# A change to a kernel

A Trainium2 kernel in raw Bass. Each change is traced through the code before it is run; then its result is given, and at the end why.

## The inputs

From the reference program:

~~~python
kernel_name = 'mk_perceiver_d1_seqx_r4_b1d950'
~~~

The reference program's inputs, by name, type and shape:

~~~text
x: float32 [64, 32, 256]
ctx_1024: float32 [64, 257, 256]
L0_xattn_Wq: float32 [256, 256]
L0_xattn_bq: float32 [256]
L0_xattn_Wk: float32 [256, 256]
L0_xattn_bk: float32 [256]
L0_xattn_Wv: float32 [256, 256]
L0_xattn_bv: float32 [256]
L0_xattn_Wo: float32 [256, 256]
L0_xattn_bo: float32 [256]
L0_attn_norm_w: float32 [256]
L0_attn_in_proj_w: float32 [256, 5152]
L0_attn_conv_w: float32 [3072, 4]
L0_attn_conv_b: float32 [3072]
L0_attn_dt_bias: float32 [32]
L0_attn_A_log: float32 [32]
L0_attn_D: float32 [32]
L0_attn_gate_norm_w: float32 [2048]
L0_attn_out_proj_w: float32 [2048, 256]
L0_ffn_W1: float32 [1024, 256]
L0_ffn_b1: float32 [1024]
L0_ffn_W2: float32 [256, 1024]
L0_ffn_b2: float32 [256]
~~~

## The kernel

This version passes the check below. Parts that the changes do not touch are left out, as marked.

~~~python
from contextlib import ExitStack
import numpy as np
import concourse.bass as bass
from concourse import mybir
F32 = mybir.dt.float32
BF16 = mybir.dt.bfloat16
F32R = mybir.dt.float32r
ALU = mybir.AluOpType
ACT = mybir.ActivationFunctionType
AX = mybir.AxisListType
ds = bass.ds
P = 128
B, L, D = 64, 32, 256
S = 257
NH, HD = 16, 16
T = B * L
NT = T // P
BT = P // L
DC = D // P
KC = 2
SW = S + 1
# ... lines 22 to 24 left out
MH, MP = 32, 64
MG, MN = 8, 64
HPG = MH // MG
TAPS = 4
D_IN = MH * MP
CONV = D_IN + 2 * MG * MN
D_PROJ = D_IN + CONV + MH
CH = D_IN // P
CB = MG * MN // P
CC = CONV // P
# ... lines 35 to 37 left out
LOG_FLOOR = -200.0
QSCALE = float(HD) ** -0.5
FH = 4 * D
FC = FH // P
QB = 127.0
Q_EPS = 1e-5
ROUND = 1.5 * 2.0 ** 23
PASSES = ((0, 0), (1, 0), (0, 1))
def high_part(eng, out, x):
    return eng.tensor_copy(out.bitcast(F32R), x)
def low_part(eng, out, x, high):
    return eng.tensor_tensor(out.bitcast(F32R), x, high, ALU.subtract)
def wait(eng, sem, value):
    if not (isinstance(value, int) and value <= 0):
        eng.wait_ge(sem, value)
class Shared:
    def __init__(self, nc, ctx):
        def sb(name, shape, dt=F32):
            return ctx.enter_context(nc.sbuf_tensor(name, shape, dt))
        self.ident = sb("ident", [P, P])
        self.later = sb("later", [P, P])
# ... lines 59 to 65 stand in the diff
        self.conv_w = sb("conv_w", [P, CC, TAPS])
        self.conv_b = sb("conv_b", [P, CC])
        self.dskip = sb("dskip", [P, CH])
        self.dt_b = sb("dt_b", [P, MH])
# ... lines 70 to 77 stand in the diff
    n = 0
# ... lines 79 to 83 left out
    def select(t, pattern, base, mult, op=ALU.is_ge, fill=0.0):
# ... lines 85 to 88 left out
    later = sh.later[:, :].rearrange("p (b s) -> p b s", b=BT)
# ... lines 90 to 107 left out
        self.eng, self.sem, self.per = eng, sem, per
    def begin(self, u, before=0):
# ... lines 110 to 113 left out
    def settled(self, back=0):
        self.eng.wait_ge(self.sem, self.base + self.n - back)
    def end(self):
        assert self.n == self.per, (self.n, self.per)
def query_phase(nc, a, sh, at):
    NL = 4
    TL = NT // NL
    with ExitStack() as ctx:
        def sb(name, shape, dt=F32):
            return ctx.enter_context(nc.sbuf_tensor(name, shape, dt))
        def sem(name):
            return ctx.enter_context(nc.semaphore(name))
# ... lines 126 to 137 left out
        bqs = sb("bqs", [P, DC])
# ... lines 139 to 141 left out
        w1 = sb("w1", [P, FC, D])
# ... lines 143 to 148 stand in the diff
        wscale = sb("wscale", [P, 2])
        wrecip = sb("wrecip", [P, 2])
        pW = [ctx.enter_context(nc.psum_tensor(f"q_pW{i}", [P, 1024], BF16)) for i in range(2)]
        pS = ctx.enter_context(nc.psum_tensor("q_pS", [P, 512], F32))
        pT = ctx.enter_context(nc.psum_tensor("q_pT", [P, 2, 512], F32))
        pQ = ctx.enter_context(nc.psum_tensor("q_pQ", [P, 2, 512], F32))
        pV = ctx.enter_context(nc.psum_tensor("q_pV", [P, 512], F32))
        made, made_dve, in_w, in_bo, in_tail, in_v = (
            sem(n) for n in ("made", "made_dve", "in_w", "in_bo", "in_tail", "in_v"))
        in_x = [sem(f"in_x{i}") for i in range(NL)]
        stats_ok, mv_ok, var_ok, std_ok, rstd_ok, xn_ok, xnT_ps, xnT_ok, q_ps, q_ok, x_ok = (
            sem(n) for n in ("stats_ok", "mv_ok", "var_ok", "std_ok", "rstd_ok", "xn_ok", "xnT_ps", "xnT_ok",
# ... lines 161 to 167 stand in the diff
        x_rows = a["x"].rearrange("(t b) l d -> (b l) t d", b=BT)
        with nc.Block() as block:
            @block.sync
            def _(sp):
                for i in range(NL):
                    sp.dma_start(sh.x[:, i * TL:(i + 1) * TL, :], x_rows[:, i * TL:(i + 1) * TL, :]
                                 ).then_inc(in_x[i], 16)
                sp.dma_start(wq[:], a["wq"].rearrange("(c p) n -> p c n", p=P)).then_inc(in_w, 16)
                sp.dma_start(bq[:], a["bq"].rearrange("(c p) -> p c", p=P), allow_slow_non_contiguous=True).then_inc(in_w, 16)
                sp.dma_start(bo[:], a["bo"].partition_broadcast(P)).then_inc(in_bo, 16)
                sp.dma_start(w1[:], a["w1"].rearrange("(j p) n -> p j n", p=P)).then_inc(in_ffn, 16)
                sp.dma_start(w2[:], a["w2"].rearrange("(c p) n -> p c n", p=P)).then_inc(in_ffn, 16)
                sp.dma_start(tail_rows[:], a["ctx"][:, S - 1, :]).then_inc(in_tail, 16)
                sp.dma_start(wk[:], a["wk"].rearrange("(c p) n -> p c n", p=P)).then_inc(in_v, 16)
                sp.dma_start(wv[:], a["wv"].rearrange("(c p) n -> p c n", p=P)).then_inc(in_v, 16)
                sp.dma_start(at.wo[:], a["wo"].rearrange("(c p) n -> p c n", p=P)).then_inc(in_v, 16)
                sp.dma_start(at.bk[:], a["bk"].rearrange("(c p) -> p c", p=P), allow_slow_non_contiguous=True).then_inc(in_v, 16)
# ... lines 185 to 191 stand in the diff
                pool.memset(ones[:, :], 1.0).then_inc(ones_ok, 1)
                pool.wait_ge(in_bo, 16)
                for i in range(NL):
                    pool.wait_ge(xn_ok, (i + 1) * TL)
# ... lines 196 to 201 stand in the diff
                act.activation(bqs[:], bq[:], ACT.Copy, scale=QSCALE).then_inc(bqs_ok, 1)
# ... lines 203 to 205 left out
                def tokens_t(t, b):
                    act.wait_ge(xnT_ps, t + 1)
                    act.activation(xnT[:, b], pT[:, b, 0:D].rearrange("p (c n) -> p c n", c=DC),
                                   ACT.Copy).then_inc(xnT_ok, 1)
# ... lines 210 to 217 stand in the diff
                        tokens_t(2 * i + b + 1, 1 - b)
# ... lines 219 to 223 left out
                act.activation(tailT[:], pV[:, 0:DC * B].rearrange("p (c b) -> p c b", c=DC),
                               ACT.Copy).then_inc(tailT_ok, 1)
# ... lines 226 to 234 stand in the diff
                for t in range(NT):
                    if t % TL == 0:
# ... lines 237 to 345 left out
class Attention:
# ... lines 347 to 353 stand in the diff
        self.bk = sb("bk", [P, DC])
        self.bv = sb("bv", [P, D])
        self.tailT = sb("tailT", [P, 2, DC, B])
        self.qmask = sb("qmask", [P, 8])
# ... lines 358 to 360 left out
def attention_phase(nc, a, sh, at):
    with ExitStack() as ctx:
        def sb(name, shape, dt=F32):
            return ctx.enter_context(nc.sbuf_tensor(name, shape, dt))
        def ps(name):
            return ctx.enter_context(nc.psum_tensor(name, [P, 512], F32))
        def sem(name):
            return ctx.enter_context(nc.semaphore(name))
        NBUF = 4
        rows = sb("ctx_rows", [P, NBUF, KC * D])
# ... lines 371 to 378 stand in the diff
        rinv = sb("rinv", [P, 2, NG])
# ... lines 380 to 385 left out
        pX = [ps(f"a_pX{i}") for i in range(3)]
        pS = [ps(f"a_pS{i}") for i in range(2)]
# ... lines 388 to 390 left out
        in_rows = [sem(f"in_rows{i}") for i in range(NBUF)]
        in_vtb = [sem(f"in_vtb{i}") for i in range(NBUF)]
# ... lines 393 to 399 stand in the diff
        stats_ok = sem("a_stats_ok")
        (qbd_ok, tailpv_ok, omr_ok) = (sem("a_" + n) for n in ("qbd_ok", "tailpv_ok", "omr_ok"))
# ... lines 402 to 412 left out
        with nc.Block() as block:
            @block.sync
            def _(sp):
                def load(k, i):
                    sp.dma_start(rows[:, i, :], ctx_rows[ds(k, 1), :, :].rearrange("a p n -> p (a n)")
                                 ).then_inc(in_rows[i], 16)
                    sp.dma_start(vtb[:, i, :], at.vtail_dram[ds(k, 1), :].rearrange("a n -> (a n)")
# ... lines 420 to 426 stand in the diff
                    sp.dma_start(sh.gate_w[:], a["gate_w"].rearrange("(j p) -> p j", p=P)).then_inc(sh.in_p, 16)
                    sp.dma_start(sh.conv_w[:], a["conv_w"].rearrange("(j p) k -> p j k", p=P)).then_inc(sh.in_p, 16)
# ... lines 429 to 435 left out
                with sp.Fori(1, B // NBUF) as t:
                    for i in range(NBUF):
                        sp.wait_ge(ctxT_ps, t * NBUF + i - NBUF + 1)
                        sp.wait_ge(tailpv_ok, t * NBUF + i - NBUF + 1)
                        load(t * NBUF + i, i)
# ... lines 441 to 452 stand in the diff
                             ).then_inc(low_ok, 1)
# ... lines 454 to 464 left out
                def step(k, j, t):
                    if not isinstance(k, int) or k > 0:
                        tail_and_mask(k - 1, (j - 1) % 2, (j - 1) % NBUF)
                    if not (isinstance(k, int) and k == B - 1):
# ... lines 469 to 482 stand in the diff
                    act.activation(ctx_in[:, i, :, :], pX[0][:, :].rearrange("p (c s) -> p c s", c=DC), ACT.Copy
                                   ).then_inc(ctxT_ok, 1)
                def step(k, j, t):
                    more = not (isinstance(k, int) and k == B - 1)
# ... lines 487 to 502 left out
            def _(dve):
# ... lines 504 to 550 left out
                def step(k, j, t):
# ... lines 552 to 578 left out
                    if j == 2 and (not isinstance(t, int) or t > 0):
# ... lines 580 to 585 stand in the diff
                def last():
# ... lines 587 to 599 left out
            def _(pe):
# ... lines 601 to 632 left out
                def scores(k, i, g):
                    if g == 0:
# ... lines 635 to 642 stand in the diff
                    for g in range(2):
# ... lines 644 to 666 left out
                def project(k):
                    pe.wait_ge(oT_ok, k + 1)
                    for c in range(DC):
                        ins = pe.matmul(pY[:, D:2 * D], oT[:, c, :], at.wo[:, c, :],
                                        start=(c == 0), stop=(c == DC - 1))
                    ins.then_inc(y_ps, 1)
                def step(k, j, t):
# ... lines 674 to 699 left out
                    if j == 1 and (not isinstance(t, int) or t > 0):
                        project(k - 2)
# ... lines 702 to 708 stand in the diff
                values(0, 0)
# ... lines 710 to 719 left out
def mamba_phase(nc, a, sh):
    NU = NT // 2
    W2 = 2 * P
    with ExitStack() as ctx:
        def sb(name, shape, dt=F32):
            return ctx.enter_context(nc.sbuf_tensor(name, shape, dt))
        def sem(name):
            return ctx.enter_context(nc.semaphore("m_" + name))
        norm_w, gate_w, conv_w, conv_b, dskip, dt_b, a_log = (
            sh.norm_w, sh.gate_w, sh.conv_w, sh.conv_b, sh.dskip, sh.dt_b, sh.a_log)
# ... lines 730 to 735 stand in the diff
        vv = sb("m_vv", [P, 2, NT])
# ... lines 737 to 744 stand in the diff
        dtr = sb("dtr", [P, 2, MH])
        dtz = sb("dtz", [P, 2, MH])
        dtz2 = sb("dtz2", [P, 2, MH])
# ... lines 748 to 762 stand in the diff
        gr = sb("gr", [P, 2, MG])
        xt = sb("xt", [P, 2, 2, W2])
# ... lines 765 to 767 left out
        pA = ctx.enter_context(nc.psum_tensor("m_pA", [P, 512], F32))
        pC = [ctx.enter_context(nc.psum_tensor(f"m_pC{i}", [P, 512], F32)) for i in range(2)]
        pZ = ctx.enter_context(nc.psum_tensor("m_pZ", [P, 512], F32))
        pM = ctx.enter_context(nc.psum_tensor("m_pM", [P, 1024], F32))
        pT = [ctx.enter_context(nc.psum_tensor(f"m_pT{i}", [P, 512], F32)) for i in range(2)]
# ... lines 773 to 779 stand in the diff
        (sd_ok, xrT_ok, dtu_ok, dec_e, tap0_ok, silu_ok, z_ok, xt_ok, sq_ok, gsd_ok) = (
            sem(n) for n in ("sd_ok", "xrT_ok", "dtu_ok", "dec_e", "tap0_ok", "silu_ok", "z_ok", "xt_ok",
                             "sq_ok", "gsd_ok"))
        (r_ok, dec_ok, wp_ok, gate_ok, s2_ok) = (sem(n) for n in ("r_ok", "dec_ok", "wp_ok", "gate_ok", "s2_ok"))
        (xrT_ps, dt_ps, m_ps, conv_ps, z_ps, g_ps, xt_ps, y_ps, ss_ps, o_ps) = (
            sem(n) for n in ("xrT_ps", "dt_ps", "m_ps", "conv_ps", "z_ps", "g_ps", "xt_ps", "y_ps", "ss_ps",
                             "o_ps"))
        FREE = 1
        NPAR = 7 + 1
# ... lines 789 to 795 stand in the diff
# ... lines 796 to 803 left out
        def passes(body):
            def run(eng):
                with eng.Fori(0, NU - 1) as u:
                    body(u, True)
# ... lines 808 to 813 stand in the diff
                pool.memset(onecol[:, :], 0.0).then_inc(one_ok, 1)
                pool.wait_ge(one_ok, 2)
# ... lines 816 to 821 stand in the diff
# ... lines 822 to 824 left out
                def gate(u, g):
                    pool.wait_ge(yadd_ok, FREE + 2 * (MG * u + g + 1))
                    pool.wait_ge(z_ok, FREE + MG * u + g + 1)
                    z = sz[:, 2 * g:2 * g + 2, :]
                    pool.tensor_tensor(z, gg[:, g % 2, :, :], z, ALU.mult).then_inc(gate_ok, 1)
                def pair_sum(u, g):
                    pool.wait_ge(sq_ok, MG * u + g + 1)
# ... lines 832 to 847 stand in the diff
                        pool.tensor_tensor(d, d, dt[:, q, :].unsqueeze(2).broadcast_to((P, MH, L)),
# ... lines 849 to 861 left out
# ... lines 862 to 867 stand in the diff
                def tap0(u, s):
                    act.wait_ge(conv_ps, NCP * u + s + 1)
                    if s == 0:
                        wait(act, g_ps, 2 * u)
                    if s == AHEAD:
                        act.wait_ge(yadd_ok, FREE + 2 * MG * u)
                    for i in range(2):
                        j = 2 * pair(s) + i
                        act.activation(conv_out(j), pC[s % 2][:, i * W2:(i + 1) * W2], ACT.Identity,
                                       bias=conv_b[:, j:j + 1], scale=conv_w[:, j, TAPS - 1:TAPS]
                                       ).then_inc(tap0_ok, 1)
# ... lines 879 to 889 left out
                def silu_z(u, g):
                    act.wait_ge(z_ps, MG * u + g + 1)
                    act.activation(sz[:, 2 * g:2 * g + 2, :].rearrange("p j n -> p (j n)"), pZ[:, :],
                                   ACT.Silu).then_inc(z_ok, 1)
# ... lines 894 to 901 stand in the diff
                def dec_exp(u, q):
                    act.wait_ge(m_ps, 2 * u + q + 1)
# ... lines 904 to 918 left out
                def body(u, more):
                    tap0(u, AHEAD)
                    dec_exp(u, 0)
# ... lines 922 to 930 stand in the diff
                    silu(u, AHEAD + 1)
# ... lines 932 to 960 left out
                    if more:
                        tap0(u + 1, 3)
# ... lines 963 to 970 stand in the diff
            @block.vector
            def _(dve):
                own_ = Chain(dve, own, OWN)
                ts, tt, stt = dve.tensor_scalar, dve.tensor_tensor, dve.scalar_tensor_tensor
# ... lines 975 to 981 stand in the diff
                own_(ts(vv[:, 0, :], mv[:, :, 1], LN_EPS, None, ALU.add))
# ... lines 983 to 1000 left out
                def norms(u):
                    for q in range(2):
                        own_(ts(h[:, q, :], sh.x[:, ds(2 * u + q, 1), :].rearrange("p a d -> p (a d)"),
# ... lines 1004 to 1013 stand in the diff
                            dt_b[:, :].unsqueeze(1).broadcast_to((P, 2, MH)), ALU.add))
                    own_.settled()
                    stt(dtn[:], dtx[:], -1.0, dtx[:], ALU.mult, ALU.min).then_inc(nabs_ok, 1)
                def dt_series(u):
# ... lines 1018 to 1040 left out
                    own_(ts(dtz[:], dtr[:], LOG_FLOOR, None, ALU.max))
# ... lines 1042 to 1052 stand in the diff
                        for i in range(2):
# ... lines 1054 to 1101 left out
                def body(u, more):
                    own_.begin(u, before=ahead)
                    taps(u, AHEAD)
                    taps(u, AHEAD + 1)
# ... lines 1106 to 1111 stand in the diff
                    group_weights(u, 0)
                    taps(u, AHEAD + 3)
                    group_weights(u, 1)
                    for k in range(4, MG):
# ... lines 1116 to 1123 stand in the diff
                    group_weights(u, 7)
# ... lines 1125 to 1166 left out
            def _(pe):
                pe.wait_ge(sh.in_w, 32)
                def project(out, col):
                    for c in range(DC):
                        ins = pe.matmul(out, sh.w_in[:, c, col:col + P], xrT[:, c, :],
                                        start=(c == 0), stop=(c == DC - 1))
                    return ins
# ... lines 1174 to 1197 stand in the diff
                        pe.wait_ge(silu_ok, NCP * u + AHEAD)
# ... lines 1199 to 1201 left out
                    tok = slice(q * P, (q + 1) * P)
# ... lines 1203 to 1255 left out
                def head_t(u):
                    pe.wait_ge(xr_ok, 2 * u + 2)
                    if not isinstance(u, int):
                        pe.wait_ge(gv_ok, FREE + u - 1)
# ... lines 1260 to 1273 stand in the diff
                    gate(u, 0)
                    decays(u, 0)
# ... lines 1276 to 1287 stand in the diff
                        gate(u, k - 1)
# ... lines 1289 to 1317 left out
                for s in range(AHEAD):
# ... lines 1319 to 1325 stand in the diff
        def sb(name, shape, dt=F32):
            return ctx.enter_context(nc.sbuf_tensor("f_" + name, shape, dt))
        def pt(name, shape, dt=F32):
# ... lines 1329 to 1334 stand in the diff
        var = sb("var", [P, NT])
# ... lines 1336 to 1345 left out
        xr2 = sb("xr2", [P, 2])
        xk2 = sb("xk2", [P, 2])
# ... lines 1348 to 1351 left out
        ge = sb("ge", [P, 2, FH])
        q2a = sb("q2a", [P, 2, FH])
        q2 = sb("q2", [P, 2, FH])
        q2T = sb("q2T", [P, FC, P], BF16)
        xb = sb("xb", [P, NT, D])
        y = sb("y", [P, 2, D])
        pT1 = pt("pT1", [P, 512])
# ... lines 1359 to 1375 stand in the diff
                    step(t, t % 2)
# ... lines 1377 to 1386 left out
        def exists(t):
            return not isinstance(t, int) or 0 <= t < NT
# ... lines 1389 to 1394 stand in the diff
                    if exists(t - 2):
                        sp.wait_ge(y_ok, t - 1)
                        sp.dma_start(out_rows[ds(t - 2, 1), :, :].rearrange("a p d -> p (a d)"), y[:, b, :]
                                     ).then_inc(stored[b], 16)
                steps(step)(sp)
                for b in range(2):
                    sp.wait_ge(stored[b], 16 * (NT // 2))
            @block.gpsimd
            def _(pool):
                pool.wait_ge(in_b2, 16)
                for i in range(4):
                    n = NT // 4
                    x = sh.x[:, i * n:(i + 1) * n, :]
                    pool.tensor_tensor(xb[:, i * n:(i + 1) * n, :], x, b2[:, :].unsqueeze(1).broadcast_to((P, n, D)),
                                       ALU.add).then_inc(xb_ok, 1)
            @block.scalar
            def _(act):
                act.wait_ge(var_ok, 1)
                act.activation(sd[:, :], var[:, :], ACT.Sqrt).then_inc(sd_ok, 1)
                def step(t, b):
                    if exists(t - 2):
                        act.wait_ge(q2T_ps, t - 1)
                        act.activation(q2T[:, :, :].rearrange("p j n -> p (j n)"), pT2[:, :], ACT.Copy,
# ... lines 1418 to 1433 stand in the diff
                ts, tt, stt = dve.tensor_scalar, dve.tensor_tensor, dve.scalar_tensor_tensor
# ... lines 1435 to 1455 left out
                own_ = Chain(dve, own, OWN)
# ... lines 1457 to 1467 stand in the diff
                            dve.wait_ge(in_b1, 16)
                        wait(dve, ge_ok, t - 1)
# ... lines 1470 to 1487 left out
                    if first:
                        if not second:
                            own_.settled()
                        wait(dve, q1T_ps, t + 2)
# ... lines 1492 to 1498 stand in the diff
                            dve.wait_ge(xb_ok, 4)
                        wait(dve, stored[b], 8 * (t - b) - 16)
# ... lines 1501 to 1506 stand in the diff
                def begin():
# ... lines 1508 to 1513 left out
            def _(pe):
                def step(t, b):
# ... lines 1516 to 1522 left out
                    if exists(t + 1):
                        pe.wait_ge(q1T_ok, t + 2)
                        wait(pe, h1_ok, t + 1)
# ... lines 1526 to 1532 stand in the diff
                        pe.wait_ge(q1_ok, t + 3)
                        wait(pe, q1T_ok, t + 2)
# ... lines 1535 to 1538 left out
                    if exists(t - 2):
# ... lines 1540 to 1548 stand in the diff
    "wq": "L0_xattn_Wq", "bq": "L0_xattn_bq", "wk": "L0_xattn_Wk", "bk": "L0_xattn_bk",
# ... lines 1550 to 1555 left out
def build(nc, a, upto=4):
    with ExitStack() as ctx:
        sh = Shared(nc, ctx)
# ... lines 1559 to 1579 left out
~~~

## The check

Each version is built for the chip and then run in the instruction-level simulator with its race detector on. The run must end, and the outputs must be finite and agree with the reference within bounds. A version can fail by a data race, a semaphore race, a deadlock, NaN or inf, wrong values, a read of memory that it has not written, or a refusal by the build. The simulator fills memory that was never written with NaN and refuses most reads of bytes that still belong to an earlier tile.

## Change 1, to the kernel above

~~~diff
--- before.py
+++ after.py
@@ -59,7 +59,7 @@
         self.causal = sb("causal", [P, P])
         self.upto = sb("upto", [P, L])
         self.x = sb("x_all", [P, NT, D])
-        self.w_in = sb("w_in", [P, DC, D_PROJ])
+        self.w_in = sb("w_in", [P, DC, D_PROJ - D_IN])
         self.w_out = sb("w_out", [P, CH, D])
         self.norm_w = sb("norm_w", [P, DC])
         self.gate_w = sb("gate_w", [P, CH])
@@ -70,8 +70,8 @@
         self.a_log = sb("a_log", [P, MH])
         self.in_w = ctx.enter_context(nc.semaphore("in_mixer_w"))
         self.in_p = ctx.enter_context(nc.semaphore("in_mixer_p"))
-        self.w1T = sb("w1T", [P, DC, FH], BF16)
-        self.w2T = sb("w2T", [P, FC, D], BF16)
+        self.w1T_dram = nc.dram_tensor("w1T_dram", (P, DC, FH), BF16).ap()
+        self.w2T_dram = nc.dram_tensor("w2T_dram", (P, FC, D), BF16).ap()
         self.wq = sb("ffn_wq", [P, 2])
         self.stats = sb("x_stats", [P, NT, 6])
 def const_masks(pool, sh, qmask, omask, made):
@@ -143,6 +143,8 @@
         w2 = sb("w2", [P, DC, FH])
         wrow = (w1[:, :, :].rearrange("p j n -> p (j n)"), w2[:, :, :].rearrange("p c n -> p (c n)"))
         tern = sb("tern", [P, 2, FC * D], BF16)
+        w1T = sb("w1T", [P, DC, FH], BF16)
+        w2T = sb("w2T", [P, FC, D], BF16)
         identb = sb("identb", [P, P], BF16)
         ones = sb("ones", [P, P])
         wsum = sb("wsum", [P, 2])
@@ -161,7 +163,7 @@
                              "q_ps", "q_ok", "x_ok"))
         tailT_ps, tailT_ok, vtail_ps, vtail_ok, out_v, bqs_ok = (
             sem(n) for n in ("tailT_ps", "tailT_ok", "vtail_ps", "vtail_ok", "out_v", "bqs_ok"))
-        high_ok, low_ok = sem("high_ok"), sem("low_ok")
+        high_ok, low_ok, qlow_ok, out_wT = (sem(n) for n in ("high_ok", "low_ok", "qlow_ok", "out_wT"))
         in_ffn, ones_ok, id_ok, wsum_ok, wsum_ps, setup, tern_ok, wT_ps, wT_ok = (
             sem(n) for n in ("in_ffn", "ones_ok", "id_ok", "wsum_ok", "wsum_ps", "setup", "tern_ok", "wT_ps",
                              "wT_ok"))
@@ -185,7 +187,11 @@
                 sp.dma_start(at.bv[:], a["bv"].partition_broadcast(P)).then_inc(in_v, 16)
                 sp.wait_ge(vtail_ok, 1)
                 sp.dma_start(at.vtail_dram, vtail[:]).then_inc(out_v, 16)
+                sp.wait_ge(wT_ok, 4)
+                sp.dma_start(sh.w1T_dram, w1T[:]).then_inc(out_wT, 16)
+                sp.dma_start(sh.w2T_dram, w2T[:]).then_inc(out_wT, 16)
                 sp.wait_ge(out_v, 16)
+                sp.wait_ge(out_wT, 32)
             @block.gpsimd
             def _(pool):
                 const_masks(pool, sh, at.qmask, at.omask, made)
@@ -196,6 +202,10 @@
                     x = sh.x[:, i * TL:(i + 1) * TL, :]
                     pool.tensor_tensor(x, x, bo[:, :].unsqueeze(1).broadcast_to((P, TL, D)), ALU.add
                                        ).then_inc(x_ok, 1)
+                for i in range(NL):
+                    pool.wait_ge(q_ok, 2 * DC * TL * (i + 1))
+                    tok = slice(i * TL * P, (i + 1) * TL * P)
+                    low_part(pool, at.qT[:, 1, :, tok], at.qT[:, 1, :, tok], at.qT[:, 0, :, tok]).then_inc(qlow_ok, 1)
             @block.scalar
             def _(act):
                 act.wait_ge(in_w, 32)
@@ -210,8 +220,9 @@
                 def query(t, b):
                     act.wait_ge(q_ps, t + 1)
                     for c in range(DC):
-                        act.activation(at.qT[:, c, ds(t * P, P)], pQ[:, b, c * P:(c + 1) * P], ACT.Identity,
-                                       bias=bqs[:, c:c + 1], scale=QSCALE).then_inc(q_ok, 1)
+                        for q in (at.qT[:, 0, c, ds(t * P, P)].bitcast(F32R), at.qT[:, 1, c, ds(t * P, P)]):
+                            act.activation(q, pQ[:, b, c * P:(c + 1) * P], ACT.Identity,
+                                           bias=bqs[:, c:c + 1], scale=QSCALE).then_inc(q_ok, 1)
                 tokens_t(0, 0)
                 with act.Fori(0, NT // 2 - 1) as i:
                     for b in range(2):
@@ -226,9 +237,9 @@
                 for i in range(4):
                     act.wait_ge(wT_ps, i + 1)
                     if i < 2:
-                        dst = sh.w1T[:, i, :]
+                        dst = w1T[:, i, :]
                     else:
-                        dst = sh.w2T[:, 4 * (i - 2):4 * (i - 1), :].rearrange("p j n -> p (j n)")
+                        dst = w2T[:, 4 * (i - 2):4 * (i - 1), :].rearrange("p j n -> p (j n)")
                     act.activation(dst, pW[i % 2][:, :], ACT.Copy).then_inc(wT_ok, 1)
             @block.vector
             def _(dve):
@@ -347,7 +358,7 @@
     def __init__(self, nc, ctx):
         def sb(name, shape, dt=F32):
             return ctx.enter_context(nc.sbuf_tensor(name, shape, dt))
-        self.qT = sb("qT", [P, DC, T])
+        self.qT = sb("qT", [P, 2, DC, T])
         self.wk = sb("wk", [P, 2, DC, D])
         self.wv = sb("wv", [P, 2, DC, D])
         self.wo = sb("wo", [P, DC, D])
@@ -371,8 +382,9 @@
         vtb = sb("vtb", [P, NBUF, D])
         ctx_in = sb("ctxT_in", [P, 2, DC, KC * P])
         ctxT = sb("ctxT", [P, 2, 2, DC, SW])
-        kT = sb("kT", [P, 2, DC, SW])
-        qbd = sb("qbd", [P, 2, DC, 8 * L])
+        k_in = sb("kT_in", [P, 2, DC, S])
+        kT = sb("kT", [P, 2, 2, DC, SW])
+        qbd = sb("qbd", [P, 2, 2, DC, 8 * L])
         prob = sb("prob", [P, 2, NG, SW])
         nmax = sb("nmax", [P, 2, NG])
         rsum = sb("rsum", [P, 2, NG])
@@ -393,7 +405,7 @@
         (ctxT_ps, k_ps, v_ps, s_ps, pT_ps, o_ps, oT_ps, y_ps) = (sem("a_" + n) for n in (
             "ctxT_ps", "k_ps", "v_ps", "s_ps", "pT_ps", "o_ps", "oT_ps", "y_ps"))
         (ctxT_ok, k_ok, p_ok) = (sem("a_" + n) for n in ("ctxT_ok", "k_ok", "p_ok"))
-        high_ok, low_ok, pad_ok = (sem("a_" + n) for n in ("high_ok", "low_ok", "pad_ok"))
+        high_ok, low_ok, klow_ok, pad_ok = (sem("a_" + n) for n in ("high_ok", "low_ok", "klow_ok", "pad_ok"))
         (tail_ok, v_ok, max_ok, pT_ok, rinv_ok, oadd_ok, onrm_ok, oT_ok, x1_ok) = (
             sem("a_" + n) for n in ("tail_ok", "v_ok", "max_ok", "pT_ok", "rinv_ok", "oadd_ok", "onrm_ok",
                                     "oT_ok", "x1_ok"))
@@ -420,7 +432,7 @@
                                  .partition_broadcast(P)).then_inc(in_vtb[i], 16)
                 for i in range(NBUF):
                     load(i, i)
-                sp.dma_start(sh.w_in[:], a["in_w"].rearrange("(c p) n -> p c n", p=P)).then_inc(sh.in_w, 16)
+                sp.dma_start(sh.w_in[:], a["in_w"].rearrange("(c p) n -> p c n", p=P)[:, :, D_IN:]).then_inc(sh.in_w, 16)
                 sp.dma_start(sh.w_out[:], a["out_w"].rearrange("(j p) n -> p j n", p=P)).then_inc(sh.in_w, 16)
                 with nc.allow_non_contiguous_dma(reason="a few small parameters"):
                     sp.dma_start(sh.norm_w[:], a["norm_w"].rearrange("(c p) -> p c", p=P)).then_inc(sh.in_p, 16)
@@ -441,12 +453,18 @@
             @block.gpsimd
             def _(pool):
                 def spread_q(k, i):
+                    for part in range(2):
+                        for c in range(DC):
+                            ins = pool.tensor_tensor(
+                                qbd[:, i, part, c, :].bitcast(F32R).rearrange("p (h l) -> p h l", h=8),
+                                at.qT[:, part, c, ds(k * L, L)].unsqueeze(1).broadcast_to((P, 8, L)),
+                                at.qmask[:, :].unsqueeze(2).broadcast_to((P, 8, L)), ALU.mult)
+                    ins.then_inc(qbd_ok, 1)
+                def keys_low(k, i):
                     for c in range(DC):
-                        ins = pool.tensor_tensor(
-                            qbd[:, i, c, :].rearrange("p (h l) -> p h l", h=8),
-                            at.qT[:, c, ds(k * L, L)].unsqueeze(1).broadcast_to((P, 8, L)),
-                            at.qmask[:, :].unsqueeze(2).broadcast_to((P, 8, L)), ALU.mult)
-                    ins.then_inc(qbd_ok, 1)
+                        pool.wait_ge(k_ok, 2 * k + c + 1)
+                        low_part(pool, kT[:, i, 1, c, 0:S], k_in[:, i, c, :], kT[:, i, 0, c, 0:S]
+                                 ).then_inc(klow_ok, 1)
                 def low(k, i):
                     pool.wait_ge(high_ok, k + 1)
                     low_part(pool, ctxT[:, i, 1, :, 0:KC * P], ctx_in[:, i, :, :], ctxT[:, i, 0, :, 0:KC * P]
@@ -469,14 +487,17 @@
                         low(k + 1, (j + 1) % 2)
                         pool.wait_ge(s_ps, 4 * k)
                         spread_q(k + 1, (j + 1) % 2)
+                        keys_low(k + 1, (j + 1) % 2)
                 low(0, 0)
                 spread_q(0, 0)
+                keys_low(0, 0)
                 steps(pool, step, lambda: tail_and_mask(B - 1, 1, NBUF - 1))
             @block.scalar
             def _(act):
                 def keys(k, i, c):
                     act.wait_ge(k_ps, 2 * k + c + 1)
-                    act.activation(kT[:, i, c, 0:S], pX[1 + c][:, 0:S], ACT.Identity,
+                    act.activation(k_in[:, i, c, :], pX[1 + c][:, 0:S], ACT.Identity, bias=at.bk[:, c:c + 1])
+                    act.activation(kT[:, i, 0, c, 0:S].bitcast(F32R), pX[1 + c][:, 0:S], ACT.Identity,
                                    bias=at.bk[:, c:c + 1]).then_inc(k_ok, 1)
                 def ctx_t(k, i):
                     act.wait_ge(ctxT_ps, k + 1)
@@ -580,6 +601,7 @@
                         statistics(t - 1)
                 for i in range(2):
                     dve.memset(ctxT[:, i, :, :, S:SW], 0.0).then_inc(pad_ok, 1)
+                    dve.memset(kT[:, i, :, :, S:SW], 0.0).then_inc(pad_ok, 1)
                 tail(0, 0)
                 high(0, 0)
                 values(0, 0)
@@ -635,8 +657,13 @@
                         pe.wait_ge(qbd_ok, k + 1)
                     pe.wait_ge(k_ok, 2 * k + g // 2 + 1)
                     wait(pe, p_ok, 4 * k + g - 1)
-                    pe.matmul(pS[g % 2][:, 0:S], qbd[:, i, g // 2, (g % 2) * P:(g % 2 + 1) * P],
-                              kT[:, i, g // 2, 0:S], start=True, stop=True).then_inc(s_ps, 1)
+                    for n, (qp, kp) in enumerate(PASSES):
+                        if kp == 1:
+                            pe.wait_ge(klow_ok, 2 * k + g // 2 + 1)
+                        ins = pe.matmul(pS[g % 2][:, 0:SW],
+                                        qbd[:, i, qp, g // 2, (g % 2) * P:(g % 2 + 1) * P].bitcast(F32R),
+                                        kT[:, i, kp, g // 2, :].bitcast(F32R), start=(n == 0), stop=(n == 2))
+                    ins.then_inc(s_ps, 1)
                 def prob_t(k, i, h):
                     pe.wait_ge(p_ok, 4 * k + 2 * h + 2)
                     wait(pe, pT_ok, 2 * k + h)
@@ -702,7 +729,7 @@
                     if not first:
                         pv(k - 1, p, (j - 1) % BT, 2)
                         pv(k - 1, p, (j - 1) % BT, 3)
-                pe.wait_ge(pad_ok, 2)
+                pe.wait_ge(pad_ok, 4)
                 ctx_t(0, 0, 0)
                 keys(0, 0, 0)
                 keys(0, 0, 1)
@@ -730,6 +757,7 @@
         a_over = sb("a_over", [P, MH])
         a_lo = sb("a_lo", [P, MH])
         a_hi = sb("a_hi", [P, MH])
+        wz = sb("wz", [P, 2, DC, D_IN])
         onecol = sb("onecol", [P, 2 * P])
         mv = sb("m_mv", [P, NT, 2])
         tmp = sb("m_tmp", [P, 2, NT])
@@ -737,8 +765,8 @@
         sd = sb("m_sd", [P, 2, NT])
         rs = sb("m_rs", [P, 2, NT])
         h = sb("m_h", [P, 2, D])
-        xr = sb("m_xr", [P, 2, D])
         xrT = sb("m_xrT", [P, DC, W2])
+        xrTs = sb("m_xrTs", [P, 2, DC, W2])
         dtx = sb("dtx", [P, 2, MH])
         dtn = sb("dtn", [P, 2, MH])
         dtu = sb("dtu", [P, 2, MH])
@@ -748,15 +776,14 @@
         dtp = sb("dtp", [P, 2, MH])
         dt = sb("dt", [P, 2, MH])
         la = sb("la", [P, 2, MH])
-        las = sb("las", [P, 2, 2, MH])
         r_ = sb("m_r", [P, 2, MH * L])
-        later = sb("m_later", [P, P])
         dec = sb("dec", [P, 2, MH * L])
         xc = sb("xc", [P, CH + CB, W2])
         cpre = sb("cpre", [P, CB, W2])
         cz = sb("cz", [P, CB, 2, W2])
         gm = sb("gm", [P, 2, MG * P])
         sz = sb("sz", [P, CH, W2])
+        wz_in = sz[:, :, :].rearrange("p (c j) n -> p c (j n)", c=DC)
         s2 = sb("s2", [P, 2, MG, P])
         gv = sb("gv", [P, 2, MG])
         gsd = sb("gsd", [P, 2, MG])
@@ -773,7 +800,8 @@
         pO = (pT[0][:, :], pT[1][:, :], pM[:, 0:512], pM[:, 512:1024])
         (one_ok, w_ok, a_split, a_own, aexp_ok, a_ok) = (
             sem(n) for n in ("one_ok", "w_ok", "a_split", "a_own", "aexp_ok", "a_ok"))
-        stats_ok, later_ok = sem("stats_ok"), sem("later_ok")
+        in_wz = sem("in_wz")
+        stats_ok, wzh_ok, wzl_ok, xlow_ok = (sem(n) for n in ("stats_ok", "wzh_ok", "wzl_ok", "xlow_ok"))
         (own, vv_ok, xr_ok, nabs_ok, la_ok, taps_ok, gm_ok, wv_ok, yadd_ok, gv_ok, gr_ok, acc_ok) = (
             sem(n) for n in ("own", "vv_ok", "xr_ok", "nabs_ok", "la_ok", "taps_ok", "gm_ok", "wv_ok",
                              "yadd_ok", "gv_ok", "gr_ok", "acc_ok"))
@@ -789,7 +817,7 @@
         NCP = CC // 2
         AHEAD = 2 * CB // 2
         NS = MG // 2
-        OWN = 25 + (TAPS - 2) * CC
+        OWN = 23 + (TAPS - 2) * CC
         def pair(s):
             return MG + s if s < AHEAD else s - AHEAD
         def conv_out(j):
@@ -808,6 +836,10 @@
                 body(NU - 1, False)
             return run
         with nc.Block() as block:
+            @block.sync
+            def _(sp):
+                for c in range(DC):
+                    sp.dma_start(wz_in[:, c, :], a["in_w"][c * P:(c + 1) * P, 0:D_IN]).then_inc(in_wz, 16)
             @block.gpsimd
             def _(pool):
                 pool.memset(cz[:], 0.0).then_inc(one_ok, 1)
@@ -816,6 +848,9 @@
                 pool.memset(onecol[:, P - 1:P], 1.0).then_inc(one_ok, 1)
                 pool.wait_ge(sh.in_p, 16 * NPAR)
                 pool.wait_ge(sh.in_w, 32)
+                for c in range(DC):
+                    pool.wait_ge(wzh_ok, c + 1)
+                    low_part(pool, wz[:, 1, c, :], wz_in[:, c, :], wz[:, 0, c, :]).then_inc(wzl_ok, 1)
                 pool.tensor_tensor(sh.w_out[:], sh.w_out[:], gate_w[:, :].unsqueeze(2).broadcast_to((P, CH, D)),
                                    ALU.mult).then_inc(w_ok, 1)
                 def group_weights(u, g):
@@ -832,16 +867,15 @@
                     v = sq[:, g % 2, :, :].rearrange("p e (q n) -> p e q n", q=2)
                     pool.tensor_tensor(s2[:, :, g, :], v[:, 0, :, :], v[:, 1, :, :], ALU.add).then_inc(s2_ok, 1)
                 def body(u, more):
+                    pool.wait_ge(xrT_ok, 2 * DC * (u + 1))
+                    low_part(pool, xrTs[:, 1], xrT[:], xrTs[:, 0]).then_inc(xlow_ok, 1)
                     for q in range(2):
                         if q == 0:
                             pool.wait_ge(la_ok, u + 1)
-                        else:
-                            pool.wait_ge(m_ps, 2 * u + 1)
-                        for part in range(2):
-                            pool.tensor_tensor(r_[:, part, :].bitcast(F32R).rearrange("p (h t) -> p h t", h=MH),
-                                               las[:, part, q, :].unsqueeze(2).broadcast_to((P, MH, L)),
-                                               sh.upto[:, :].unsqueeze(1).broadcast_to((P, MH, L)),
-                                               ALU.mult).then_inc(r_ok, 1)
+                        pool.tensor_tensor(r_[:, q, :].rearrange("p (h t) -> p h t", h=MH),
+                                           la[:, q, :].unsqueeze(2).broadcast_to((P, MH, L)),
+                                           sh.upto[:, :].unsqueeze(1).broadcast_to((P, MH, L)),
+                                           ALU.mult).then_inc(r_ok, 1)
                     for q in range(2):
                         pool.wait_ge(dec_e, 2 * u + q + 1)
                         d = dec[:, q, :].rearrange("p (h t) -> p h t", h=MH)
@@ -862,6 +896,9 @@
             @block.scalar
             def _(act):
                 act.sem_inc(z_ok, FREE)
+                def gate_weights(c):
+                    act.wait_ge(in_wz, 16 * (c + 1))
+                    act.activation(wz[:, 0, c, :].bitcast(F32R), wz_in[:, c, :], ACT.Copy).then_inc(wzh_ok, 1)
                 act.wait_ge(vv_ok, 1)
                 act.activation(sd[:], vv[:], ACT.Sqrt).then_inc(sd_ok, 1)
                 act.wait_ge(sh.in_p, 16 * NPAR)
@@ -894,8 +931,9 @@
                 def tokens_t(u):
                     act.wait_ge(xrT_ps, u + 1)
                     for c in range(DC):
-                        act.activation(xrT[:, c, :], pA[:, c * W2:(c + 1) * W2], ACT.Copy,
-                                       scale=norm_w[:, c:c + 1]).then_inc(xrT_ok, 1)
+                        for x in (xrT[:, c, :], xrTs[:, 0, c, :].bitcast(F32R)):
+                            act.activation(x, pA[:, c * W2:(c + 1) * W2], ACT.Copy,
+                                           scale=norm_w[:, c:c + 1]).then_inc(xrT_ok, 1)
                 def dt_exp(u):
                     act.wait_ge(nabs_ok, u + 1)
                     act.activation(dtu[:], dtn[:], ACT.Exp).then_inc(dtu_ok, 1)
@@ -922,9 +960,9 @@
                     tap0(u, AHEAD + 1)
                     dec_exp(u, 1)
                     silu_z(u, 0)
+                    tap0(u, AHEAD + 2)
                     for s in range(AHEAD):
                         silu(u, s)
-                    tap0(u, AHEAD + 2)
                     silu(u, AHEAD)
                     silu_z(u, 1)
                     tap0(u, AHEAD + 3)
@@ -963,8 +1001,10 @@
                 act.wait_ge(a_split, 4)
                 act.activation(a_lo[:, :], a_lo[:, :], ACT.Exp).then_inc(aexp_ok, 1)
                 act.activation(a_hi[:, :], a_hi[:, :], ACT.Exp).then_inc(aexp_ok, 1)
+                gate_weights(0)
                 tokens_t(0)
                 dt_exp(0)
+                gate_weights(1)
                 for s in range(AHEAD):
                     tap0(0, s)
                 passes(body)(act)
@@ -975,7 +1015,6 @@
                 for begun in (acc_ok, gv_ok, yadd_ok):
                     dve.sem_inc(begun, FREE)
                 own_.begin(0)
-                high_part(dve, later[:, :], sh.later[:, :]).then_inc(later_ok, 1)
                 for t in range(NT):
                     own_(dve.bn_aggr(mv[:, t, :], sh.stats[:, t, :]))
                 own_.settled()
@@ -1004,10 +1043,11 @@
                                 mv[:, ds(2 * u + q, 1), 0:1].rearrange("p a n -> p (a n)"),
                                 rs[:, 0, ds(2 * u + q, 1)], ALU.subtract, ALU.mult))
                     own_.settled()
-                    for q in range(2):
-                        ts(xr[:, q, :], h[:, q, :], rs[:, 1, ds(2 * u + q, 1)], None, ALU.mult).then_inc(xr_ok, 1)
                     x = sh.x[:, ds(2 * u, 2), :]
                     own_(tt(x, x, h[:], ALU.add))
+                    own_.settled()
+                    for q in range(2):
+                        ts(h[:, q, :], h[:, q, :], rs[:, 1, ds(2 * u + q, 1)], None, ALU.mult).then_inc(xr_ok, 1)
                 def dt_raw(u):
                     dve.wait_ge(dt_ps, u + 1)
                     own_(tt(dtx[:], pA[:, 0:W2].rearrange("p (q n) -> p q n", q=2)[:, :, P - MH:P],
@@ -1042,11 +1082,7 @@
                     own_.settled()
                     own_(tt(dtr[:], dtz[:], a_hi[:, :].unsqueeze(1).broadcast_to((P, 2, MH)), ALU.mult))
                     own_.settled()
-                    own_(ts(la[:], dtr[:], LOG_FLOOR, None, ALU.max))
-                    own_.settled()
-                    own_(high_part(dve, las[:, 0], la[:]))
-                    own_.settled()
-                    low_part(dve, las[:, 1], la[:], las[:, 0]).then_inc(la_ok, 1)
+                    ts(la[:], dtr[:], LOG_FLOOR, None, ALU.max).then_inc(la_ok, 1)
                 def taps(u, s):
                     dve.wait_ge(tap0_ok, CC * u + 2 * s + 2)
                     for k in range(1, TAPS):
@@ -1106,6 +1142,8 @@
                     if not (isinstance(u, int) and u == 0):
                         for q in range(2):
                             statistics(u - 1, q)
+                    if more:
+                        norms(u + 1)
                     taps(u, AHEAD + 2)
                     masked(u, 0)
                     masked(u, 1)
@@ -1116,8 +1154,6 @@
                         taps(u, AHEAD + k)
                         skip_add(u, k - 4)
                         group_weights(u, k - 2)
-                        if k == 6 and more:
-                            norms(u + 1)
                     skip_add(u, 4)
                     group_weights(u, 6)
                     skip_add(u, 5)
@@ -1174,24 +1210,29 @@
                 def conv(u, s):
                     wait(pe, taps_ok, CC * u + 2 * s - 2)
                     for i in range(2):
-                        ins = project(pC[s % 2][:, i * W2:(i + 1) * W2], D_IN + (2 * pair(s) + i) * P)
+                        ins = project(pC[s % 2][:, i * W2:(i + 1) * W2], (2 * pair(s) + i) * P)
                     ins.then_inc(conv_ps, 1)
                 def gate(u, g):
                     pe.wait_ge(z_ok, FREE + MG * u + g)
+                    if g == 0:
+                        pe.wait_ge(xlow_ok, u + 1)
                     for i in range(2):
-                        ins = project(pZ[:, i * W2:(i + 1) * W2], (2 * g + i) * P)
+                        col = (2 * g + i) * P
+                        for n, (wp, xp) in enumerate(PASSES):
+                            for c in range(DC):
+                                ins = pe.matmul(pZ[:, i * W2:(i + 1) * W2], wz[:, wp, c, col:col + P].bitcast(F32R),
+                                                xrTs[:, xp, c, :].bitcast(F32R),
+                                                start=(n == 0 and c == 0), stop=(n == 2 and c == DC - 1))
                     ins.then_inc(z_ps, 1)
                 def decays(u, q):
-                    pe.wait_ge(r_ok, 2 * (2 * u + q + 1))
+                    pe.wait_ge(r_ok, 2 * u + q + 1)
                     if q == 0:
                         pe.wait_ge(acc_ok, FREE + 2 * MG * u)
                     else:
                         pe.wait_ge(dec_e, 2 * u + 1)
                     for i in range(2):
-                        for part in range(2):
-                            ins = pe.matmul(pM[:, i * 512:(i + 1) * 512], later[:, :].bitcast(F32R),
-                                            r_[:, part, i * 512:(i + 1) * 512].bitcast(F32R),
-                                            start=(part == 0), stop=(part == 1))
+                        ins = pe.matmul(pM[:, i * 512:(i + 1) * 512], sh.later[:, :],
+                                        r_[:, q, i * 512:(i + 1) * 512], start=True, stop=True)
                     ins.then_inc(m_ps, 1)
                 def products(u, q):
                     if q == 0:
@@ -1260,14 +1301,14 @@
                     for c in range(DC):
                         for q in range(2):
                             ins = pe.transpose(pA[:, c * W2 + q * P:c * W2 + (q + 1) * P],
-                                               xr[:, q, c * P:(c + 1) * P], sh.ident[:])
+                                               h[:, q, c * P:(c + 1) * P], sh.ident[:])
                     ins.then_inc(xrT_ps, 1)
                 def head_dt(u):
-                    pe.wait_ge(xrT_ok, DC * (u + 1))
+                    pe.wait_ge(xrT_ok, 2 * DC * (u + 1))
                     for q in range(2):
                         for c in range(DC):
                             ins = pe.matmul(pA[:, q * P:(q + 1) * P], xrT[:, c, q * P:(q + 1) * P],
-                                            sh.w_in[:, c, D_PROJ - P:D_PROJ], start=(c == 0), stop=(c == DC - 1))
+                                            sh.w_in[:, c, -P:], start=(c == 0), stop=(c == DC - 1))
                     ins.then_inc(dt_ps, 1)
                 def body(u, more):
                     conv(u, AHEAD)
@@ -1276,12 +1317,12 @@
                     conv(u, AHEAD + 1)
                     decays(u, 1)
                     conv(u, AHEAD + 2)
+                    conv(u, AHEAD + 3)
                     gate(u, 1)
                     products(u, 0)
-                    conv(u, AHEAD + 3)
                     x_t(u, 0)
+                    gate(u, 2)
                     products(u, 1)
-                    gate(u, 2)
                     for k in range(4, MG):
                         conv(u, AHEAD + k)
                         x_t(u, k - 3)
@@ -1319,7 +1360,7 @@
                     conv(0, s)
                 pe.wait_ge(one_ok, 3)
                 pe.wait_ge(w_ok, 1)
-                pe.wait_ge(later_ok, 1)
+                pe.wait_ge(wzl_ok, DC)
                 passes(body)(pe)
 def ffn_phase(nc, a, sh):
     with ExitStack() as ctx:
@@ -1329,6 +1370,8 @@
             return ctx.enter_context(nc.psum_tensor("f_" + name, shape, dt))
         def sem(name):
             return ctx.enter_context(nc.semaphore("f_" + name))
+        w1T = sb("w1T", [P, DC, FH], BF16)
+        w2T = sb("w2T", [P, FC, D], BF16)
         b1 = sb("b1", [P, FH])
         b2 = sb("b2", [P, D])
         mv = sb("mv", [P, NT, 2])
@@ -1359,17 +1402,17 @@
         p1 = pt("p1", [P, 2 * 512])
         pT2 = pt("pT2", [P, 2 * 512])
         p2 = [pt(f"p2{i}", [P, 512]) for i in range(2)]
+        in_wT = sem("in_wT")
         in_b1, in_b2, mv_ok, var_ok, sd_ok, rstd_ok, hn_ok, am_ok, xb_ok, own = (
             sem(n) for n in ("in_b1", "in_b2", "mv_ok", "var_ok", "sd_ok", "rstd_ok", "hn_ok", "am_ok",
                              "xb_ok", "own"))
         q1_ok, q1T_ps, q1T_ok, h_ps, h1_ok, ge_ok, q2a_ok, q2_ok, q2T_ps, q2T_ok, y_ps, y_ok = (
             sem(n) for n in ("q1_ok", "q1T_ps", "q1T_ok", "h_ps", "h1_ok", "ge_ok", "q2a_ok", "q2_ok",
                              "q2T_ps", "q2T_ok", "y_ps", "y_ok"))
-        xk2_ok = sem("xk2_ok")
         stored = [sem(f"stored{i}") for i in range(2)]
         out_rows = a["out"].rearrange("(t b) l d -> t (b l) d", b=BT)
         FIRST, LAST = 3, NT - 4
-        OWN = 5
+        OWN = 6
         def steps(step):
             def run(eng, begin=None, after=None):
                 for t in range(-3, FIRST):
@@ -1389,6 +1432,8 @@
         with nc.Block() as block:
             @block.sync
             def _(sp):
+                sp.dma_start(w1T[:], sh.w1T_dram).then_inc(in_wT, 16)
+                sp.dma_start(w2T[:], sh.w2T_dram).then_inc(in_wT, 16)
                 sp.dma_start(b1[:], a["b1"].partition_broadcast(P)).then_inc(in_b1, 16)
                 sp.dma_start(b2[:], a["b2"].partition_broadcast(P)).then_inc(in_b2, 16)
                 def step(t, b):
@@ -1418,16 +1463,12 @@
                                        bias=-ROUND).then_inc(q2T_ok, 1)
                     if exists(t):
                         act.wait_ge(h1_ok, t + 1)
+                        wait(act, q2a_ok, t - 1)
                         act.activation(ge[:, b, :], h1[:, b, :], ACT.Gelu).then_inc(ge_ok, 1)
                     if exists(t + 2):
                         act.wait_ge(q1T_ps, t + 3)
                         act.activation(q1T[:, :, :].rearrange("p c n -> p (c n)"), pT1[:, 0:D], ACT.Copy,
                                        bias=-ROUND).then_inc(q1T_ok, 1)
-                    if exists(t - 1):
-                        act.wait_ge(xk2_ok, t)
-                        wait(act, q2_ok, t - 2)
-                        act.activation(q2a[:, 1 - b, :], ge[:, 1 - b, :], ACT.Copy, bias=ROUND,
-                                       scale=xk2[:, 1 - b:2 - b]).then_inc(q2a_ok, 1)
                 steps(step)(act)
             @block.vector
             def _(dve):
@@ -1457,11 +1498,6 @@
                 def step(t, b):
                     if not isinstance(t, int):
                         own_.begin(t - FIRST, before=ahead[0])
-                    if exists(t - 2):
-                        dve.wait_ge(q2a_ok, t - 1)
-                        wait(dve, q2T_ps, t - 3)
-                        ts(q2[:, b, :], q2a[:, b, :], ROUND + QB, ROUND - QB - 1.0, ALU.min, ALU.max
-                           ).then_inc(q2_ok, 1)
                     if exists(t):
                         dve.wait_ge(h_ps, t + 1)
                         if isinstance(t, int) and t == 0:
@@ -1492,7 +1528,10 @@
                         ts(q1[:, 1 - b, :], hq, -QB - 1.0, ROUND, ALU.max, ALU.add).then_inc(q1_ok, 1)
                     if second:
                         own_.settled(back=1)
-                        ts(xk2[:, m], xr2[:, m], QB, None, ALU.mult).then_inc(xk2_ok, 1)
+                        own_(ts(xk2[:, m], xr2[:, m], QB, None, ALU.mult))
+                        own_.settled()
+                        ts(q2a[:, 1 - b, :], ge[:, 1 - b, :], xk2[:, m], QB, ALU.mult, ALU.min
+                           ).then_inc(q2a_ok, 1)
                     if exists(t - 2):
                         dve.wait_ge(y_ps, t - 1)
                         if isinstance(t, int) and t == 2:
@@ -1501,6 +1540,11 @@
                         stt(y[:, b, :], p2[b][:, 0:D], so2[:, b:b + 1],
                             xb[:, ds(t - 2, 1), :].rearrange("p a d -> p (a d)"), ALU.mult, ALU.add
                             ).then_inc(y_ok, 1)
+                    if second:
+                        dve.wait_ge(q2a_ok, t)
+                        wait(dve, q2T_ps, t - 2)
+                        ts(q2[:, 1 - b, :], q2a[:, 1 - b, :], -QB - 1.0, ROUND, ALU.max, ALU.add
+                           ).then_inc(q2_ok, 1)
                     if not isinstance(t, int):
                         own_.end()
                 ahead = [0]
@@ -1526,7 +1570,7 @@
                         for i in range(2):
                             for c in range(DC):
                                 ins = pe.matmul(p1[:, i * 512:(i + 1) * 512], q1T[:, c, :],
-                                                sh.w1T[:, c, i * 512:(i + 1) * 512],
+                                                w1T[:, c, i * 512:(i + 1) * 512],
                                                 start=(c == 0), stop=(c == DC - 1))
                         ins.then_inc(h_ps, 1)
                     if exists(t + 2):
@@ -1540,9 +1584,10 @@
                         pe.wait_ge(q2T_ok, t - 1)
                         wait(pe, y_ok, t - 3)
                         for j in range(FC):
-                            ins = pe.matmul(p2[b][:, 0:D], q2T[:, j, :], sh.w2T[:, j, :],
+                            ins = pe.matmul(p2[b][:, 0:D], q2T[:, j, :], w2T[:, j, :],
                                             start=(j == 0), stop=(j == FC - 1))
                         ins.then_inc(y_ps, 1)
+                pe.wait_ge(in_wT, 32)
                 steps(step)(pe)
 NAMES = {
     "x": "x", "ctx": "ctx_1024",
~~~

### Trace

1. Hunks in order.
- Shared: `w_in` shrinks to 3104 columns; `w1T`/`w2T` become DRAM tensors.
- Query: local `w1T`/`w2T`, new `qlow_ok` and `out_wT`, two store DMAs, a Pool `low_part` on `qT`, doubled `q_ok` increments.
- Attention: `qT`, `kT` and `qbd` gain a high/low dimension; new `k_in` and `klow_ok`; `pad_ok` target goes to 4; scores take three F32R passes over SW=258 columns.
- Mamba: `wz`, `wz_in` (a view of `sz`), `in_wz`, `wzh_ok`, `wzl_ok`, `xlow_ok`, `xrTs`; `xr`, `las` and `later` go; `r_` and `la` return to plain fp32; `norms` moves; `OWN` is 23; convs, gates and `tap0` are reordered.
- FFN: weights reloaded under `in_wT`; `q2a` moves from ACT to DVE; `xk2_ok` goes; `OWN` is 6.

2. `w_in` indices. D_IN=2048, CONV=2048+1024=3072, D_PROJ=5152, so 3104 columns remain. `conv` now uses `(2*pair(s)+i)*P`, with D_IN subtracted: the last column group is j=23, 2944..3071. The dt block `-P:` is 2976..3103, whose last 32 are the dt columns, as `P - MH:P` reads. This fits.

3. Query counts. TL=4 and DC=2, so each tile adds 4 to `q_ok`; Pool waits 16, 32, 48, 64 for `2 * DC * TL * (i + 1)`. Each i covers 512 tokens. The in-place subtract reads `qT[:,1]` and `qT[:,0]` only after those increments. Could PE overwrite `pQ` early because counts doubled? PE's wait is left out. ACT's `tokens_t(2*i+b+1)` precedes later queries and the Trainium skill calls ACT strict FIFO, which gives some order, but the deciding PE line is not printed.

4. Query stores. `sp.wait_ge(wT_ok, 4)` covers four activations into `w1T` and `w2T`. Two DMAs share `out_wT`, and the only wait is for 32, the sum of both, so no partial total is used. The FFN reload likewise shares `in_wT` and PE waits 32.

5. Attention keys. ACT writes `k_in`, then `kT[:, i, 0]`, whose completion raises `k_ok`; Pool waits `2*k+c+1` and subtracts. For k=0 that is 1, then 2. Scores wait `klow_ok` at `2*k + g//2 + 1`: g=0,1 need 1 and g=2,3 need 2. The pass order (0,0),(1,0),(0,1) puts the low keys last, so `kp == 1` is guarded in time. The pad column S:SW is written by two added memsets; four increments in all meet `pad_ok` 4. All 258 columns are thus written, and 258 fp32 is inside one bank.

6. Spread. `spread_q` makes four Pool instructions and only the last increments. Both `part` values are written per (i, c), and PE reads qp 0 and 1. Space grows by k_in 4112 B, kT 4128 B, qbd 4096 B and qT 16384 B, against 16384 B and 8192 B released: a small net.

7. Mamba chain counts. Removed `own_` calls are the `la` one and the `high_part(las)` one, so 25 - 2 = 23. The `later` copy used its own increment. In `norms`, x gets h added under `own_`, then `settled`, then h is scaled in place. Does h get overwritten while PE transposes it? `norms(u+1)` follows `dt_raw(u)`, which waited `dt_ps` u+1; PE issues `head_dt(u)` after `head_t(u)` consumed h, and matmuls complete in order. That closes.

8. `r_`. Pool writes `r_[:, q]`; the removed `m_ps` wait guarded a shared buffer, now per q. Rewriting at u+1 follows Pool's `dec_e` 2u+q+1 waits in body u, and each `dec_e` comes after `m_ps`. `decays` waits r_ok 2u+q+1: 1 and 2 at u=0. Right.

9. `xrTs`. Each `tokens_t` gives 4 `xrT_ok`; Pool and `head_dt` both wait 4(u+1). `gate` waits `xlow_ok` u+1 at g=0. Start-up: `gate_weights(0)`, `tokens_t(0)`, `dt_exp(0)`, `gate_weights(1)` on ACT; Pool waits `wzh_ok` 1, 2 before its body. `dt_exp(0)` depends on DVE and PE's `head_dt`, not on Pool's low parts, so no cycle shows.

10. `wz_in` aliasing `sz`. 16·256 = 4096 floats = DC·2048, a matching view. The first `sz` write is `silu_z(0,0)`, after `z_ps`, after PE's `wzl_ok` 2, so both reads of `wz_in` are over. No overlap in that direction.

11. Who makes the DMA data visible? SP issues, back to back with no wait:
`for c in range(DC): sp.dma_start(wz_in[:, c, :], ...).then_inc(in_wz, 16)`.
ACT then does `act.wait_ge(in_wz, 16 * (c + 1))`. For c=0 the threshold is 16 while two DMAs with 16 increments each are in flight on the one semaphore. Is 16 proof that DMA 0 landed? The Trainium skill's DMA page says a DMA's engines finish independently, each posting +1, and that with two DMAs in flight on one semaphore the earlier's wait can be met by the later's increments. For example, 12 from DMA 0 plus 4 from DMA 1 make 16, with four engines' partitions of `wz_in[:, 0, :]` still unwritten. Nothing else orders ACT's read: `vv_ok`, `sh.in_p` and `a_split` precede it but none follows the `wz_in` load. Nor does SP wait between the two. The threshold of 32 for c=1 is sound; the threshold of 16 is not. Other loads in flight together either have a semaphore each (`in_x[i]`) or are waited on by total.

12. Body order. PE's conv(AHEAD+3) needs taps of AHEAD+1, which DVE does before `norms`; ACT's tap0(AHEAD+2) follows conv(AHEAD+2), needing `dec_e` 2u+1 from `dec_exp(u,0)`. gate(u,1) needs `silu_z(u,0)`, issued before that tap0. No cycle is visible.

13. FFN. `own_(xk2)` makes 6. ge[b] of tile t is guarded by `q2a_ok` t-1, the count of tile t-2. q2 for tile t-1 waits `q2T_ps` t-2, freeing tile t-3. The clamp then `+ROUND` keeps -128..127 rounding, with `bias=-ROUND` on ACT. Sound.

14. Weighing. The printed arithmetic holds elsewhere; the partial wait on `in_wz` is a wait that increments of either DMA can meet, present on every schedule because nothing separates the two issues. A detector should name it as a semaphore race; a data race on `wz_in` is its consequence. Forecast: C.

Verdict before the run: it fails with a semaphore race (chance of passing: 8 in 100).

### Result

The version failed with a semaphore race.

~~~text
SemaphoreRace: Activation (I-3156) waits for semaphore $184 m_in_wz >= 16, which can be met by SP (I-2932) (incremented it to 16) and also by SP (I-2933) (incremented it to 32): on hardware the wait may pass after either.
~~~

## Trying a fix

Step 11 found it. I-2932 and I-2933 are the SP loads for c=0 and c=1; Activation I-3156 is `act.wait_ge(in_wz, 16 * (c + 1))` at c=0, value 16. Each load needs its own semaphore, which keeps the staged `gate_weights(0)` and `gate_weights(1)`.

~~~diff
--- before.py
+++ after.py
@@ -801,5 +801,5 @@
         (one_ok, w_ok, a_split, a_own, aexp_ok, a_ok) = (
             sem(n) for n in ("one_ok", "w_ok", "a_split", "a_own", "aexp_ok", "a_ok"))
-        in_wz = sem("in_wz")
+        in_wz = [sem(f"in_wz{c}") for c in range(DC)]
         stats_ok, wzh_ok, wzl_ok, xlow_ok = (sem(n) for n in ("stats_ok", "wzh_ok", "wzl_ok", "xlow_ok"))
         (own, vv_ok, xr_ok, nabs_ok, la_ok, taps_ok, gm_ok, wv_ok, yadd_ok, gv_ok, gr_ok, acc_ok) = (
@@ -840,5 +840,5 @@
             def _(sp):
                 for c in range(DC):
-                    sp.dma_start(wz_in[:, c, :], a["in_w"][c * P:(c + 1) * P, 0:D_IN]).then_inc(in_wz, 16)
+                    sp.dma_start(wz_in[:, c, :], a["in_w"][c * P:(c + 1) * P, 0:D_IN]).then_inc(in_wz[c], 16)
             @block.gpsimd
             def _(pool):
@@ -898,5 +898,5 @@
                 act.sem_inc(z_ok, FREE)
                 def gate_weights(c):
-                    act.wait_ge(in_wz, 16 * (c + 1))
+                    act.wait_ge(in_wz[c], 16)
                     act.activation(wz[:, 0, c, :].bitcast(F32R), wz_in[:, c, :], ACT.Copy).then_inc(wzh_ok, 1)
                 act.wait_ge(vv_ok, 1)
~~~

Each semaphore now has one DMA as its only source, so 16 means that the half of `wz_in` which ACT reads has landed. SP still issues both loads without a wait, so no cycle is added. One more semaphore is taken after $184; the printed names behind it leave room under 256. The main risk is a later fault in the mixer or FFN that the first message hid. A pass is likely. Chance of passing: 87 in 100.

The patched version passed the check.

The run confirms that splitting `in_wz` removes the reported race and that nothing else fails in the simulator; the patched version was not run on a chip. The patch cures the fault: each load raises its own count. It gives up one semaphore and keeps both the back-to-back issue and the staged `gate_weights`. The printed lines show no other place to mend: `out_wT` and `in_wT` are waited for at their totals.

## Why change 1 failed

The Trainium skill's DMA page carries the rule: a DMA's engines finish independently, so a count shared by two DMAs in flight can reach the first one's share before that DMA has landed. For DMAs in flight together, the total, or a semaphore for each DMA, is proof. A later DMA may share the count if it is ordered after the wait, or after the increments that the wait counted; SP orders neither here.

Before the change the gate weights came with the whole of `w_in`, and PE read them after `pe.wait_ge(sh.in_w, 32)`, the total of both loads on that semaphore.

By that page a chip could be harmed too: ACT could copy stale bytes of `wz_in[:, 0, :]` into `wz`, giving wrong gate weights (not run).

The trace in hindsight. Step 11 decided it, and its point that the threshold for c=1 is sound holds, because that threshold is the total.

Step 1 is false where it says that the mixer's `OWN` is 23: it is `23 + (TAPS - 2) * CC`, which is 71. Step 7's 25 - 2 = 23 is right for the constant term.

Step 3 left PE's wait open because the line is not printed, and step 12 saw no cycle without the omitted lines. The patched version passes without touching either, which settles both for the simulator only. Step 14 ranked a semaphore race first, which the message bears out.

To carry over. When a change puts several DMAs on one semaphore, compare each wait's threshold with the total of all increments that may be in flight at that wait: a partial threshold such as 16 of 32 proves nothing about which load landed. The threshold is sound when every further increment is ordered after the wait or after the increments that it counts.
